# A change to a kernel

A Trainium2 kernel in raw Bass. Each change is traced through the code before it is run; then its result is given, and at the end why.

## The inputs

From the reference program:

~~~python
kernel_name = 'mk_flamingo_gated_d1_seqx_r8_3654a6'
~~~

The reference program's inputs, by name, type and shape:

~~~text
x: float32 [8, 128, 256]
ctx_2048: float32 [8, 128, 256]
g_xattn: float32 [1]
g_ffn: float32 [1]
L0_xattn_w: float32 [256]
L0_xattn_u: float32 [256]
L0_ffn_SU_ug: float32 [256]
L0_ffn_SU_dp: float32 [1024]
L0_ffn_Wscale_ug: float32 [2048]
L0_ffn_Wscale_dp: float32 [256]
L0_ffn_W_up: float32 [1024, 256]
L0_ffn_W_gate: float32 [1024, 256]
L0_ffn_W_down: float32 [256, 1024]
~~~

## The kernel

This version passes the check below.

~~~python
from contextlib import ExitStack
import concourse.bass as bass
from concourse import mybir
F32 = mybir.dt.float32
F32R = mybir.dt.float32r
ALU = mybir.AluOpType
ACT = mybir.ActivationFunctionType
P = 128
NB = 8
C = 256
INTER = 1024
CT = C // P
JT = INTER // P
GB = 2
NG = NB // GB
GT = GB * P
GROUPS = ((0,), (1,), (2,), (3,))
LAST = len(GROUPS) - 1
SLOTS = len(GROUPS) * JT
EPS = 1e-5
C_MAX, C_MIN = 56.0, -50.0
M_NEG, M_POS = 0.45, 0.05
SCALE_DP = INTER ** -0.5
V_W, V_U, V_SUG, V_SDP, V_SUP, V_SGATE, V_WDP, V_GATE = 0, 2, 4, 6, 14, 22, 30, 32
NV = 34
WARM = GT
NBANKS = 4
LAG = 6
TAIL = 3
WHOLE = ()
HELD = (0, 1)
RING = 4
NM = JT // 2
PE_STAGES = {
    -1: [("warm", 9), ("keys", 0), ("warm", 5), ("center", 0), ("w", 0), ("warm", 2), ("x_part", 0), ("w", 1), ("w_rest", 0), ("keys", 1), ("w", 2),
        ("w_rest", 1), ("w", 3), ("y_part", 0), ("w_rest", 2), ("ones", 0), ("w_rest", 3), ("m", 0), ("warm_ug", 2), ("keys", 2)],
    1: [("m", 1)],
    2: [("m", 2)],
    3: [("m", 3), ("fwht", 1)],
    4: [("keys", 3), ("ones", 1)],
    9: [("fwht", 2)],
    12: [("ones", 2)],
    17: [("fwht", 3)],
    19: [("ones", 3)],
}
ACT_STAGES = {
    -1: [("setup", 0), ("own", 0), ("decay", 0), ("keys", 0), ("ratio", 0), ("signs", 0), ("ve1", 1), ("norm1", 1), ("center", 0), ("recip", 0), ("w_hi", 0),
        ("w_hi", 1), ("w_lo", 0), ("w_hi", 2), ("w_lo", 1), ("w_hi", 3), ("keys", 1), ("ve1", 2), ("square", 0), ("ve1", 3), ("w_hi", 4), ("rstd2", 0),
        ("norm1", 2), ("f_hi", 0), ("m_hi", 0), ("w_lo", 2), ("recip", 1), ("w_lo", 3), ("w_hi", 5), ("keys", 2)],
    1: [("m_hi", 1), ("w_hi", 6), ("x_hi", 1)],
    2: [("m_hi", 2), ("w_hi", 7)],
    3: [("m_hi", 3), ("square", 1)],
    4: [("exp_block", (("recip", 2), ("rstd2", 1), ("keys", 3))), ("f_hi", 1)],
    6: [("x_hi", 2)],
    9: [("square", 2)],
    12: [("exp_block", (("rstd2", 2), ("recip", 3))), ("f_hi", 2)],
    15: [("x_hi", 3)],
    17: [("square", 3)],
    19: [("exp_block", (("rstd2", 3),)), ("f_hi", 3)],
}
DVE_STAGES = {
    -1: [("stats1", 0), ("setup_rows", 0), ("norm1", 0), ("setup_shift", 0), ("stats1", 1), ("outs", 0), ("scan_a", 0), ("mix_den", 0),
        ("av", 0), ("scan_av", 0), ("mix_num", 0), ("estimate", 0), ("newton", 0), ("stats1", 2), ("stats1", 3),
        ("scan_a", 1), ("root", 0), ("f_scaled", 0), ("mix_den", 1), ("f_lo", 0), ("m_lo", 0), ("av", 1), ("scan_av", 1), ("mix_num", 1),
        ("estimate", 1), ("newton", 1), ("x1", 1)],
    0: [("scan_a", 2)],
    1: [("mix_den", 2), ("x_lo", 1), ("m_lo", 1)],
    2: [("m_lo", 2)],
    3: [("scan_av", 2), ("m_lo", 3), ("mix_num", 2)],
    4: [("root", 1), ("f_scaled", 1), ("f_lo", 1), ("estimate", 2), ("newton", 2)],
    5: [("x1", 2)],
    6: [("x_lo", 2), ("scan_a", 3)],
    8: [("mix_den", 3), ("scan_av", 3)],
    9: [("mix_num", 3)],
    12: [("root", 2), ("f_scaled", 2), ("f_lo", 2), ("estimate", 3)],
    13: [("newton", 3), ("x1", 3)],
    15: [("x_lo", 3)],
    19: [("root", 3), ("f_scaled", 3), ("f_lo", 3)],
}
POOL_STAGES = {
    -1: [("rstd1", 0), ("rstd1", 1), ("fly", 0), ("fly", 1), ("fly", 2), ("error", 0), ("fly", 3), ("fly", 6), ("rstd1", 2), ("fly", 4), ("rstd1", 3),
        ("fly", 5), ("fly", 7), ("w_lo", 4), ("error", 1), ("w_lo", 5), ("av", 2), ("norm1", 3)],
    1: [("w_lo", 6)],
    2: [("w_lo", 7)],
    3: [("error", 2)],
    5: [("av", 3)],
    6: [("x1_first", 0)],
    8: [("sum", 2)],
    11: [("error", 3)],
    17: [("sum", 3)],
}
def stages(table):
    return [part for q in range(-1, SLOTS) for item in table.get(q, []) for part in (item[1] if item[0] == "exp_block" else (item,))]
def places(table, name):
    return [g for n, g in stages(table) if n == name]
def group(q):
    return q // JT
def width(q):
    return GT * len(GROUPS[group(q)])
FILLS = []
for q in range(-1, SLOTS):
    if q >= 0:
        FILLS += [("up", q)] if width(q) == GT else [("gate", q), ("up", q)]
    FILLS += [item for item in PE_STAGES.get(q, []) if item[0] == "w"]
INDEX = {item: n for n, item in enumerate(FILLS)}
HALVES = [item for item in FILLS if item[0] in ("gate", "up")]
FILLED = {item: n + 1 for n, item in enumerate(HALVES)}
W_HI, M_HI = (places(ACT_STAGES, n) for n in ("w_hi", "m_hi"))
W_FULL, W_REST = (places(PE_STAGES, n) for n in ("w", "w_rest"))
X_HI = places(ACT_STAGES, "x_hi")
M_FULL = places(PE_STAGES, "m")
SHARED = ("norm1", "av", "error", "w_lo", "m_lo", "fly", "x_lo")
ON_DVE = {n: places(DVE_STAGES, n) for n in SHARED}
ON_POOL = {n: places(POOL_STAGES, n) for n in SHARED}
ON_ACT = {n: places(ACT_STAGES, n) for n in SHARED}
def build(nc, x, xt, ct, rows, consts, weights, w_down, out):
    with ExitStack() as stack:
        def sb(name, shape, dt=F32):
            return stack.enter_context(nc.sbuf_tensor(name, shape, dt))
        def bank(name):
            return stack.enter_context(nc.psum_tensor(name, [P, 512], F32))
        def sem(name):
            return stack.enter_context(nc.semaphore(name))
        X = sb("X", [P, NB, C])
        XT = sb("XT", [P, NG, CT, GT])
        V = sb("V", [P, NG, CT, GB, P])
        VR = sb("VR", [1, C])
        HI = sb("HI", [P, 3 * P + NV])
        STEP = sb("STEP", [P, GT])
        STEPR = sb("STEPR", [P, GT], F32R)
        WPLUS = sb("WPLUS", [P, C], F32R)
        TG = sb("TG", [P, 2])
        DEC, SUMU, CUR, RATIO, MPOS, NEGM, OUTS = (sb(n, [P, CT]) for n in ("DEC", "SUMU", "CUR", "RATIO", "MPOS", "NEGM", "OUTS"))
        NHALF = sb("NHALF", [P, GB])
        EPSC = sb("EPSC", [P, 1])
        ONES = sb("ONES", [P, P])
        MEAN, OWN = (sb(n, [P, P], F32R) for n in ("MEAN", "OWN"))
        GG = sb("GG", [P, CT, CT, P], F32R)
        AT = sb("AT", [P, CT, CT, P], F32R)
        D0 = sb("D0", [P, CT, GB, P])
        ALPHA = sb("ALPHA", [P, JT])
        WN = sb("WN", [P, 2, JT, C])
        WTH = sb("WTH", [P, 2, JT, CT, P], F32R)
        WTL = sb("WTL", [P, 2, JT, CT, P], F32R)
        DN = sb("DN", [P, JT, C])
        NI = sb("NI", [P, P], F32R)
        DB = sb("DB", [P, JT, C])
        MH = sb("MH", [P, JT, C], F32R)
        ML = sb("ML", [P, JT, C], F32R)
        BS1 = sb("BS1", [P, NB, 6])
        MV1 = sb("MV1", [P, NB, 2])
        VE1, RS1, NM1, NMR = (sb(n, [P, NB]) for n in ("VE1", "RS1", "NM1", "NMR"))
        EA = sb("EA", [P, NG - len(HELD), CT, GB, P])
        SQ = sb("SQ", [P, CT * GT + 1])
        SP_ = sb("SP_", [P, CT * GT + 1])
        YT = sb("YT", [P, CT, GT])
        DEN, R0 = (sb(n, [P, 2, CT, GB, P]) for n in ("DEN", "R0"))
        XH = sb("XH", [P, CT, GT], F32R)
        XL = sb("XL", [P, CT, GT], F32R)
        FSQ = sb("FSQ", [P, CT, GT])
        FSUM = sb("FSUM", [P, GT])
        RR, RB = (sb(n, [P, GT]) for n in ("RR", "RB"))
        FN = sb("FN", [P, CT, GT])
        FH = sb("FH", [P, NG, CT, GT], F32R)
        FL = sb("FL", [P, NG, CT, GT], F32R)
        S = sb("S", [P, RING * GT])
        H = sb("H", [P, RING * GT])
        HH = sb("HH", [P, JT, 2 * GT], F32R)
        HL = sb("HL", [P, JT, 2 * GT], F32R)
        UG = [bank(f"UG{i}") for i in range(NBANKS)]
        OD = bank("OD")
        KZ = bank("KZ")
        FX = bank("FX")
        VB = bank("VB")
        HAD, NEG, IDENT, VT = HI[:, 0:P], HI[:, P:2 * P], HI[:, 2 * P:3 * P], HI[:, 3 * P:3 * P + NV]
        x_in = [sem(f"x{i}_in") for i in range(3)]
        xt_in = [sem(f"xt{i}_in") for i in range(3)]
        ctx_in = [sem(f"ctx{i}_in") for i in range(3)]
        const_in, row_in, down_in, stored = (sem(n) for n in ("const_in", "row_in", "down_in", "stored"))
        w_in = {(m, h): sem(f"w{m}{h}_in") for m in range(2) for h in range(2)}
        steps_set, plus_clear, pads, d_clear, half, eps_set, ones_set, own_set = (sem(n) for n in (
            "steps_set", "plus_clear", "pads", "d_clear", "half", "eps_set", "ones_set", "own_set"))
        tanh_gate, decay_low, c_ready, m_ready, ratio_ready, decay_set, alpha, outs = (sem(n) for n in (
            "tanh_gate", "decay_low", "c_ready", "m_ready", "ratio_ready", "decay_set", "alpha", "outs"))
        signs, wplus, steps_r, centers, at_ready = (sem(n) for n in (
            "signs", "wplus", "steps_r", "centers", "at_ready"))
        filled, m_full, m_hi, w_full, w_hi, w_left, ni_ready = (sem(n) for n in (
            "filled", "m_full", "m_hi", "w_full", "w_hi", "w_left", "ni_ready"))
        by_dve, by_pool, by_act = ({n: sem(f"{n}_{e}") for n in SHARED} for e in ("dve", "pool", "act"))
        stats1, mv1, ve1, nm1, rstd1, shifted, k_turned, a_ready = (sem(n) for n in (
            "stats1", "mv1", "ve1", "nm1", "rstd1", "shifted", "k_turned", "a_ready"))
        scanned_a, scanned_v, den_ready, av_ready, num_ready = (sem(n) for n in ("scanned_a", "scanned_v", "den_ready", "av_ready", "num_ready"))
        ln_ready, r0_ready, y0_ready, y_ready, y_first = (sem(n) for n in ("ln_ready", "r0_ready", "y0_ready", "y_ready", "y_first"))
        x1_first, x1_ready, x_hi, f_full, squared, summed, v_full, log_ready, rr_ready = (sem(n) for n in (
            "x1_first", "x1_ready", "x_hi", "f_full", "squared", "summed", "v_full", "log_ready", "rr_ready"))
        e_ready, f_scaled, f_hi, f_lo = (sem(n) for n in ("e_ready", "f_scaled", "f_hi", "f_lo"))
        silu_ready, h_ready, h_hi, h_lo, down_full, out_ready = (sem(n) for n in (
            "silu_ready", "h_ready", "h_hi", "h_lo", "down_full", "out_ready"))
        def arrival(g):
            return min(g, 2)
        def total(g, t):
            if g == LAST:
                return (FX, VB)[t][:, 0:GT * len(GROUPS[g])]
            return (OD, KZ)[g % 2][:, t * GT:(t + 1) * GT]
        def fill(item):
            if item[0] == "m":
                return (KZ, KZ, VB, OD)[M_FULL.index(item[1])]
            return UG[INDEX[item] % NBANKS]
        def ring(tile, q):
            n, places = width(q), RING * GT // width(q)
            return tile[:, q % places * n:(q % places + 1) * n]
        def before(q):
            return q - RING
        def gate_part(q):
            return fill(("up", q))[:, 0:GT] if width(q) == GT else fill(("gate", q))[:, :]
        def up_part(q):
            return fill(("up", q))[:, GT:2 * GT] if width(q) == GT else fill(("up", q))[:, :]
        def wait_bank_free(eng, item):
            if item[0] == "m":
                k = M_FULL.index(item[1])
                if k == 0:
                    eng.wait_ge(a_ready, 2)
                elif k == 1:
                    wait_shared(eng, "m_lo", M_FULL[0])
                elif k == 2:
                    eng.wait_ge(a_ready, 3)
                else:
                    eng.wait_ge(x1_ready, 1)
                return
            n = INDEX[item] - NBANKS
            if n >= 0:
                kind, k = FILLS[n]
                if kind == "up":
                    eng.wait_ge(h_ready, k + 1)
                elif kind == "gate":
                    eng.wait_ge(silu_ready, k + 1)
                else:
                    wait_shared(eng, kind + "_lo", k)
        def wait_shared(eng, name, *items):
            for on, done in ((ON_DVE, by_dve), (ON_POOL, by_pool), (ON_ACT, by_act)):
                counts = [on[name].index(n) + 1 for n in items if n in on[name]]
                if counts:
                    eng.wait_ge(done[name], max(counts))
        def w_part(tile, n):
            m, j = n % 2, 2 * (n // 2)
            return tile[:, m, j:j + 2, :, :].rearrange("p j t q -> p (j t q)")
        def n_part(n):
            return WN[:, n % 2, 2 * (n // 2):2 * (n // 2) + 2, :].rearrange("p j c -> p (j c)")
        def m_part(tile, a):
            return tile[:, 2 * a:2 * a + 2, :].rearrange("p j c -> p (j c)")
        def exps(g):
            if g in HELD:
                return OD[:, :].rearrange("p (t b q) -> p t b q", t=CT, b=GB)
            return EA[:, g - len(HELD), :, :, :]
        def values(g):
            if g in HELD:
                return OD[:, :].rearrange("p (t b q) -> p t b q", t=CT, b=GB)
            return V[:, g, :, :, :]
        def states(tile):
            return tile[:, 0:CT * GT].rearrange("p (t b q) -> p t b q", t=CT, b=GB)
        def lanes(tile):
            return tile.rearrange("p t b q -> p (t b) q")
        def normalise(eng, g, done):
            eng.wait_ge(rstd1, g + 1)
            for b in range(GB):
                n = GB * g + b
                i = eng.tensor_scalar(X[:, n, :], X[:, n, :], MV1[:, n, 0:1], RS1[:, n:n + 1], ALU.subtract, ALU.mult)
            i.then_inc(done, 1)
        def multiply_values(eng, g, done):
            eng.wait_ge(ctx_in[arrival(g)], 16)
            if g in HELD:
                eng.wait_ge(den_ready, g + 1)
            else:
                eng.wait_ge(a_ready, g + 1)
            eng.tensor_tensor(lanes(values(g)), lanes(exps(g)), lanes(V[:, g, :, :, :]), ALU.mult).then_inc(done, 1)
        def reciprocal_error(eng, g, done):
            eng.wait_ge(r0_ready, g + 1)
            eng.tensor_tensor(lanes(DEN[:, g % 2, :, :, :]), lanes(DEN[:, g % 2, :, :, :]), lanes(R0[:, g % 2, :, :, :]), ALU.mult).then_inc(done, 1)
        def split_weight(eng, n, done):
            eng.wait_ge(w_hi, W_HI.index(n) + 1)
            src = fill(("w", n))[:, :] if n in W_FULL else n_part(n)
            eng.tensor_tensor(w_part(WTL, n), src, w_part(WTH, n).bitcast(F32), ALU.subtract).then_inc(done, 1)
        def split_x1(eng, g, done):
            eng.wait_ge(x_hi, X_HI.index(g) + 1)
            if X_HI.index(g):
                eng.wait_ge(f_full, g)
            eng.tensor_tensor(XL[:, :, :], XT[:, g, :, :], XH[:, :, :].bitcast(F32), ALU.subtract).then_inc(done, 1)
        def fly(eng, n, done):
            level, h, sign = n // 4, n // 2 % 2, n % 2
            half = slice(h * JT // 2, (h + 1) * JT // 2)
            if level:
                wait_shared(eng, "fly", 2 * h, 2 * h + 1)
                s, d = (a[:, half, :].rearrange("p (two r) c -> p two (r c)", two=2) for a in (DB, DN))
                eng.tensor_tensor(d[:, sign, :], s[:, 0, :], s[:, 1, :], ALU.subtract if sign else ALU.add).then_inc(done, 1)
            else:
                eng.wait_ge(down_in, 16)
                s, d = (a[:, half, :].rearrange("p (i two) c -> p i two c", two=2) for a in (DN, DB))
                eng.tensor_tensor(d[:, :, sign, :], s[:, :, 0, :], s[:, :, 1, :], ALU.subtract if sign else ALU.add).then_inc(done, 1)
        block = stack.enter_context(nc.Block())
        @block.sync
        def _(sp):
            def load_x(i):
                b = slice(GB * i, GB * (i + 1) if i < 2 else NB)
                sp.dma_start(X[:, b, :], x[:, b, :]).then_inc(x_in[i], 16)
            def load_xt(i):
                g = slice(i, i + 1 if i < 2 else NG)
                sp.dma_start(XT[:, g, :, :], xt[:, g, :, :]).then_inc(xt_in[i], 16)
            def load_ctx(i):
                g = slice(i, i + 1 if i < 2 else NG)
                sp.dma_start(V[:, g, :, :, :], ct[:, g, :, :, :]).then_inc(ctx_in[i], 16)
            def load_w(m, h):
                j = slice(h * JT // 2, (h + 1) * JT // 2)
                sp.dma_start(WN[:, m, j, :], weights[:, m, j, :]).then_inc(w_in[m, h], 16)
            load_x(0)
            sp.dma_start(VR[:, :], rows).then_inc(row_in, 16)
            sp.dma_start(HI[:, :], consts).then_inc(const_in, 16)
            load_x(1)
            load_ctx(0)
            sp.dma_start(DN[:, :, :], w_down).then_inc(down_in, 16)
            load_w(0, 0)
            load_xt(0)
            load_w(1, 0)
            load_x(2)
            load_w(0, 1)
            load_w(1, 1)
            load_ctx(1)
            load_xt(1)
            load_ctx(2)
            load_xt(2)
            for g in range(LAST):
                sp.wait_ge(out_ready, CT * (g + 1))
                sp.dma_start(out[:, g, :, :], XT[:, g, :, :]).then_inc(stored, 16)
            for t in range(CT):
                sp.wait_ge(out_ready, CT * LAST + t + 1)
                sp.dma_start(out[:, GROUPS[LAST][0]:NG, t, :], XT[:, GROUPS[LAST][0]:NG, t, :]).then_inc(stored, 16)
            sp.wait_ge(stored, 16 * (LAST + CT))
        @block.gpsimd
        def _(pool):
            pool.memset(ONES[:, :], 1.0 / C).then_inc(ones_set, 1)
            pool.memset(WPLUS[:, :].bitcast(F32), 0.0).then_inc(plus_clear, 1)
            pool.iota(STEP[:, :].rearrange("p (b q) -> p b q", b=GB), [[0, GB], [-1, P]], 0, 0, allow_small_or_imprecise_dtypes=True).then_inc(steps_set, 1)
            pool.wait_ge(steps_set, 1)
            pool.tensor_copy(STEPR[:, :], STEP[:, :]).then_inc(steps_r, 1)
            pool.memset(D0[:, :, :, :], 0.0).then_inc(d_clear, 1)
            pool.memset(NHALF[:, :], -0.5).then_inc(half, 1)
            pool.memset(MEAN[:, :].bitcast(F32), -1.0 / C).then_inc(ones_set, 1)
            pool.memset(SQ[:, 0:1], 0.0).then_inc(pads, 1)
            pool.memset(SP_[:, 0:1], 0.0).then_inc(pads, 1)
            pool.memset(EPSC[:, :], EPS * C).then_inc(eps_set, 1)
            def stage(name, g):
                if name == "rstd1":
                    pool.wait_ge(half, 1)
                    pool.wait_ge(ve1, g + 1)
                    pool.tensor_tensor(RS1[:, GB * g:GB * (g + 1)], VE1[:, GB * g:GB * (g + 1)], NHALF[:, :], ALU.pow).then_inc(rstd1, 1)
                elif name == "fly":
                    fly(pool, g, by_pool["fly"])
                elif name == "x1_first":
                    pool.wait_ge(f_full, 1)
                    pool.tensor_tensor(XT[:, 0, :, :], XT[:, 0, :, :], YT[:, :, :], ALU.add).then_inc(x1_first, 1)
                elif name == "norm1":
                    normalise(pool, g, by_pool["norm1"])
                elif name == "w_lo":
                    split_weight(pool, g, by_pool["w_lo"])
                elif name == "av":
                    multiply_values(pool, g, by_pool["av"])
                elif name == "error":
                    reciprocal_error(pool, g, by_pool["error"])
                elif name == "x_lo":
                    split_x1(pool, g, by_pool["x_lo"])
                elif name == "sum":
                    pool.wait_ge(squared, CT + g)
                    if g > 2:
                        pool.wait_ge(v_full, g)
                    pool.tensor_tensor(FSUM[:, :], FSQ[:, 0, :], FSQ[:, 1, :], ALU.add).then_inc(summed, 1)
            for q in range(-1, SLOTS):
                if q >= 0:
                    n = width(q)
                    pool.wait_ge(h_hi, q + 1)
                    pool.tensor_tensor(HL[:, q % JT, 0:n], ring(H, q), HH[:, q % JT, 0:n].bitcast(F32), ALU.subtract).then_inc(h_lo, 1)
                for name, g in POOL_STAGES.get(q, []):
                    stage(name, g)
        @block.scalar
        def _(act):
            def stage(name, g):
                if name == "setup":
                    act.preload_act_table_set("exp_and_others")
                    act.wait_ge(const_in, 16)
                    act.activation(TG[:, 0:1], VT[:, V_GATE:V_GATE + 1], ACT.Tanh, scale=-1.0).then_inc(tanh_gate, 1)
                    act.activation(TG[:, 1:2], VT[:, V_GATE + 1:V_GATE + 2], ACT.Tanh).then_inc(tanh_gate, 1)
                    act.preload_act_table_set("natural_log_exp_and_others")
                elif name == "decay":
                    act.wait_ge(d_clear, 1)
                    act.wait_ge(decay_low, 1)
                    for t in range(CT):
                        act.activation(D0[:, t, :, 1:P], D0[:, t, :, 1:P], ACT.Exp, bias=DEC[:, t:t + 1]).then_inc(decay_set, 1)
                elif name == "ratio":
                    act.wait_ge(c_ready, 2)
                    act.activation(RATIO[:, :], CUR[:, :], ACT.Exp).then_inc(ratio_ready, 1)
                elif name == "own":
                    act.wait_ge(const_in, 16)
                    act.activation(OWN[:, :], IDENT, ACT.Copy, bias=-1.0 / C).then_inc(own_set, 1)
                    act.activation(NI[:, :], IDENT, ACT.Copy, scale=-1.0).then_inc(ni_ready, 1)
                elif name == "signs":
                    act.wait_ge(const_in, 16)
                    for o in range(CT):
                        for t in range(CT):
                            act.activation(GG[:, o, t, :], NEG if o and t else HAD, ACT.Copy, scale=VT[:, V_SUG + t:V_SUG + t + 1]).then_inc(signs, 1)
                elif name == "center":
                    act.wait_ge(centers, 1)
                    act.activation(AT[:, :, :, :].rearrange("p o t q -> p t o q"), FX[:, :].rearrange("p (t o q) -> p t o q", t=CT, o=CT),
                                   ACT.Copy).then_inc(at_ready, 1)
                elif name == "ve1":
                    act.wait_ge(mv1, g + 1)
                    part = slice(GB * g, GB * (g + 1))
                    if g > 1:
                        act.activation(VE1[:, part], MV1[:, part, 1], ACT.Copy, bias=EPS).then_inc(ve1, 1)
                    if g in ON_ACT["norm1"]:
                        act.activation(NM1[:, part], MV1[:, part, 0], ACT.Copy, scale=-1.0).then_inc(nm1, 1)
                elif name == "norm1":
                    act.wait_ge(rstd1, g + 1)
                    act.wait_ge(nm1, ON_ACT["norm1"].index(g) + 1)
                    for n in range(GB * g, GB * (g + 1)):
                        act.activation(NMR[:, n:n + 1], NM1[:, n:n + 1], ACT.Copy, scale=RS1[:, n:n + 1]).then_inc(shifted, 1)
                    for b in range(GB):
                        n = GB * g + b
                        act.wait_ge(shifted, GB * ON_ACT["norm1"].index(g) + b + 1)
                        i = act.activation(X[:, n, :], X[:, n, :], ACT.Identity, scale=RS1[:, n:n + 1], bias=NMR[:, n:n + 1])
                    i.then_inc(by_act["norm1"], 1)
                elif name == "keys":
                    act.wait_ge(k_turned, g + 1)
                    if g == 0:
                        act.wait_ge(m_ready, 2)
                    elif g in HELD:
                        act.wait_ge(y_first, CT)
                    for t in range(CT):
                        i = act.activation(exps(g)[:, t, :, :], (VB if g == 2 else KZ)[:, t * GT:(t + 1) * GT].rearrange("p (b q) -> p b q", b=GB),
                                           ACT.Exp, bias=NEGM[:, t:t + 1])
                    i.then_inc(a_ready, 1)
                elif name == "recip":
                    act.wait_ge(den_ready, g + 1)
                    if g > 1:
                        act.wait_ge(y0_ready, g - 1)
                        wait_shared(act, "error", g - 2)
                    act.activation(R0[:, g % 2, :, :, :], DEN[:, g % 2, :, :, :], ACT.Ln).then_inc(ln_ready, 1)
                    act.wait_ge(ln_ready, g + 1)
                    act.activation(R0[:, g % 2, :, :, :], R0[:, g % 2, :, :, :], ACT.Exp, scale=-1.0).then_inc(r0_ready, 1)
                elif name == "exp_block":
                    act.preload_act_table_set("natural_log_exp_and_others")
                    for part in g:
                        stage(*part)
                    act.preload_act_table_set("silu_and_others")
                elif name == "w_hi":
                    if g in W_FULL:
                        act.wait_ge(w_full, W_FULL.index(g) + 1)
                        src = fill(("w", g))[:, :]
                    else:
                        act.wait_ge(w_in[g % 2, 1], 16)
                        src = n_part(g)
                    act.activation(w_part(WTH, g), src, ACT.Copy).then_inc(w_hi, 1)
                elif name == "w_lo":
                    act.wait_ge(w_left, W_REST.index(g) + 1)
                    act.activation(w_part(WTL, g), fill(("w", g))[:, :], ACT.Copy).then_inc(by_act["w_lo"], 1)
                elif name == "m_hi":
                    act.wait_ge(m_full, M_FULL.index(g) + 1)
                    act.activation(m_part(MH, g), fill(("m", g))[:, :], ACT.Copy).then_inc(m_hi, 1)
                elif name == "x_hi":
                    act.wait_ge(x1_ready, g)
                    if X_HI.index(g):
                        act.wait_ge(f_full, g)
                    act.activation(XH[:, :, :], XT[:, g, :, :], ACT.Copy).then_inc(x_hi, 1)
                elif name == "square":
                    act.wait_ge(f_full, g + 1)
                    if g > 2:
                        act.wait_ge(summed, g - 2)
                    elif g:
                        act.wait_ge(v_full, g)
                    fx = FX[:, :].rearrange("p (t n) -> p t n", t=CT)
                    if g:
                        act.activation(FSQ[:, :, :], fx, ACT.Square).then_inc(squared, 1)
                    else:
                        for t in range(CT):
                            act.activation(FSQ[:, t, :], fx[:, t, :], ACT.Square).then_inc(squared, 1)
                elif name == "rstd2":
                    act.wait_ge(v_full, g + 1)
                    if g == 0:
                        act.wait_ge(eps_set, 1)
                    act.activation(RR[:, :], VB[:, 0:GT], ACT.Ln, bias=EPSC[:, 0:1]).then_inc(log_ready, 1)
                    act.wait_ge(log_ready, g + 1)
                    if g:
                        act.wait_ge(e_ready, 3 * g)
                    act.activation(RR[:, :], RR[:, :], ACT.Exp, scale=-0.5).then_inc(rr_ready, 1)
                elif name == "f_hi":
                    for t in range(CT):
                        act.wait_ge(f_scaled, CT * g + t + 1)
                        act.activation(FH[:, g, t, :], FN[:, t, :], ACT.Copy).then_inc(f_hi, 1)
            def hi(q):
                n = width(q)
                act.wait_ge(h_ready, q + 1)
                act.activation(HH[:, q % JT, 0:n], ring(H, q), ACT.Copy).then_inc(h_hi, 1)
            def gate(q):
                j = q % JT
                if q == 0:
                    act.preload_act_table_set("silu_and_others")
                if before(q) >= 0:
                    act.wait_ge(h_ready, before(q) + 1)
                act.wait_ge(filled, FILLED["up" if width(q) == GT else "gate", q])
                act.activation(ring(S, q), gate_part(q), ACT.Silu, scale=VT[:, V_SGATE + j:V_SGATE + j + 1]).then_inc(silu_ready, 1)
                if q:
                    hi(q - 1)
            for q in range(-1, SLOTS):
                if q >= 0:
                    gate(q)
                for name, g in ACT_STAGES.get(q, []):
                    stage(name, g)
            hi(SLOTS - 1)
        @block.vector
        def _(dve):
            def setup_rows():
                dve.wait_ge(row_in, 16)
                dve.wait_ge(plus_clear, 1)
                dve.tensor_scalar(WPLUS[0:1, :], VR[:, :], 0.0, None, ALU.max).then_inc(wplus, 1)
                dve.wait_ge(wplus, 1)
                dve.scalar_tensor_tensor(out=WPLUS[32:33, :], in0=VR[:, :], scalar=0.0, in1=WPLUS[0:1, :].bitcast(F32),
                                         op0=ALU.max, op1=ALU.subtract).then_inc(wplus, 1)
                dve.wait_ge(const_in, 16)
                dve.tensor_scalar(DEC[:, :], VT[:, V_W:V_W + CT], 0.0, None, ALU.min).then_inc(decay_low, 1)
            def setup_shift():
                dve.wait_ge(const_in, 16)
                dve.scalar_tensor_tensor(out=SUMU[:, :], in0=VT[:, V_W:V_W + CT], scalar=0.0, in1=VT[:, V_U:V_U + CT],
                                         op0=ALU.max, op1=ALU.add).then_inc(c_ready, 1)
                dve.wait_ge(c_ready, 1)
                dve.tensor_scalar(CUR[:, :], SUMU[:, :], C_MAX, C_MIN, ALU.min, ALU.max).then_inc(c_ready, 1)
                dve.wait_ge(c_ready, 2)
                dve.tensor_scalar(MPOS[:, :], CUR[:, :], 0.0, -M_POS, ALU.max, ALU.mult).then_inc(m_ready, 1)
                dve.wait_ge(m_ready, 1)
                dve.scalar_tensor_tensor(out=NEGM[:, :], in0=CUR[:, :], scalar=-M_NEG, in1=MPOS[:, :], op0=ALU.mult, op1=ALU.add).then_inc(m_ready, 1)
            def scan(tile, g, steps, done):
                dve.tensor_tensor_scan(tile[:, 1:CT * GT + 1], D0[:, :, :, :].rearrange("p t b q -> p (t b q)"), steps,
                                       0.0, ALU.mult, ALU.add).then_inc(done, 1)
                dve.wait_ge(done, 2 * g + 1)
                dve.memset(tile[:, P:CT * GT:P], 0.0).then_inc(done, 1)
            def stage(name, g):
                if name == "setup_rows":
                    setup_rows()
                elif name == "setup_shift":
                    setup_shift()
                elif name == "outs":
                    dve.wait_ge(const_in, 16)
                    dve.scalar_tensor_tensor(out=ALPHA[:, :], in0=VT[:, V_SUP:V_SUP + JT], scalar=SCALE_DP, in1=VT[:, V_SDP:V_SDP + JT],
                                             op0=ALU.mult, op1=ALU.mult).then_inc(alpha, 1)
                    dve.wait_ge(const_in, 16)
                    dve.wait_ge(tanh_gate, 2)
                    dve.tensor_scalar(OUTS[:, :], VT[:, V_WDP:V_WDP + CT], TG[:, 1:2], None, ALU.mult).then_inc(outs, 1)
                elif name == "stats1":
                    dve.wait_ge(x_in[arrival(g)], 16)
                    part = slice(GB * g, GB * (g + 1))
                    for n in range(GB * g, GB * (g + 1)):
                        dve.bn_stats(BS1[:, n, :], X[:, n, :]).then_inc(stats1, 1)
                    dve.wait_ge(stats1, (g + 1) * GB)
                    for n in range(GB * g, GB * (g + 1)):
                        i = dve.bn_aggr(MV1[:, n, :], BS1[:, n, :])
                    i.then_inc(mv1, 1)
                    if g < 2:
                        dve.wait_ge(mv1, g + 1)
                        dve.tensor_scalar(VE1[:, part], MV1[:, part, 1], EPS, None, ALU.add).then_inc(ve1, 1)
                elif name == "norm1":
                    normalise(dve, g, by_dve["norm1"])
                elif name == "av":
                    multiply_values(dve, g, by_dve["av"])
                elif name == "scan_a":
                    dve.wait_ge(decay_set, CT)
                    dve.wait_ge(pads, 2)
                    if g:
                        dve.wait_ge(den_ready, g)
                    dve.wait_ge(a_ready, g + 1)
                    scan(SQ, g, OD[:, :] if g in HELD else EA[:, g - len(HELD), :, :, :].rearrange("p t b q -> p (t b q)"), scanned_a)
                elif name == "scan_av":
                    if g:
                        dve.wait_ge(num_ready, g)
                    wait_shared(dve, "av", g)
                    scan(SP_, g, OD[:, :] if g in HELD else V[:, g, :, :, :].rearrange("p t b q -> p (t b q)"), scanned_v)
                elif name == "mix_den":
                    if g == 0:
                        dve.wait_ge(ratio_ready, 1)
                    elif g == 2:
                        dve.wait_ge(y_first, CT)
                    elif g > 2:
                        dve.wait_ge(y_ready, g - 2)
                    dve.wait_ge(scanned_a, 2 * g + 2)
                    for t in range(CT):
                        i = dve.scalar_tensor_tensor(out=DEN[:, g % 2, t, :, :], in0=exps(g)[:, t, :, :], scalar=RATIO[:, t:t + 1],
                                                     in1=states(SQ)[:, t, :, :], op0=ALU.mult, op1=ALU.add)
                    i.then_inc(den_ready, 1)
                elif name == "mix_num":
                    dve.wait_ge(scanned_v, 2 * g + 2)
                    num = values(g)
                    for t in range(CT):
                        i = dve.scalar_tensor_tensor(out=num[:, t, :, :], in0=num[:, t, :, :], scalar=RATIO[:, t:t + 1],
                                                     in1=states(SP_)[:, t, :, :], op0=ALU.mult, op1=ALU.add)
                    i.then_inc(num_ready, 1)
                elif name == "error":
                    reciprocal_error(dve, g, by_dve["error"])
                elif name == "estimate":
                    dve.wait_ge(r0_ready, g + 1)
                    dve.wait_ge(num_ready, g + 1)
                    if g:
                        dve.tensor_tensor(lanes(values(g)), lanes(values(g)), lanes(R0[:, g % 2, :, :, :]), ALU.mult).then_inc(y0_ready, 1)
                    else:
                        dve.wait_ge(tanh_gate, 1)
                        dve.scalar_tensor_tensor(out=lanes(values(g)), in0=lanes(values(g)), scalar=TG[:, 0:1], in1=lanes(R0[:, g % 2, :, :, :]),
                                                 op0=ALU.mult, op1=ALU.mult).then_inc(y0_ready, 1)
                elif name == "newton":
                    wait_shared(dve, "error", g)
                    dve.wait_ge(y0_ready, g + 1)
                    if g:
                        dve.scalar_tensor_tensor(out=lanes(values(g)), in0=lanes(DEN[:, g % 2, :, :, :]), scalar=2.0, in1=lanes(values(g)),
                                                 op0=ALU.subtract, op1=ALU.mult).then_inc(y_ready, 1)
                    else:
                        for t in range(CT):
                            dve.scalar_tensor_tensor(out=YT[:, t, :].rearrange("p (b q) -> p b q", b=GB), in0=DEN[:, 0, t, :, :], scalar=2.0,
                                                     in1=values(g)[:, t, :, :], op0=ALU.subtract, op1=ALU.mult).then_inc(y_first, 1)
                elif name == "x1":
                    dve.wait_ge(y_ready, g)
                    dve.wait_ge(tanh_gate, 1)
                    dve.wait_ge(xt_in[arrival(g)], 16)
                    xg = XT[:, g, :, :].rearrange("p t (b q) -> p (t b) q", q=P)
                    dve.scalar_tensor_tensor(out=xg, in0=lanes(values(g)), scalar=TG[:, 0:1], in1=xg, op0=ALU.mult, op1=ALU.add).then_inc(x1_ready, 1)
                elif name == "x_lo":
                    split_x1(dve, g, by_dve["x_lo"])
                elif name == "root":
                    var = VB[:, 0:GT]
                    dve.wait_ge(rr_ready, g + 1)
                    dve.scalar_tensor_tensor(out=var, in0=var, scalar=EPS * C, in1=RR[:, :], op0=ALU.add, op1=ALU.mult).then_inc(e_ready, 1)
                    dve.wait_ge(e_ready, 3 * g + 1)
                    dve.tensor_tensor(var, var, RR[:, :], ALU.mult).then_inc(e_ready, 1)
                    dve.wait_ge(e_ready, 3 * g + 2)
                    dve.scalar_tensor_tensor(out=RB[:, :], in0=var, scalar=3.0, in1=RR[:, :], op0=ALU.subtract, op1=ALU.mult).then_inc(e_ready, 1)
                elif name == "f_scaled":
                    dve.wait_ge(e_ready, 3 * g + 3)
                    if g:
                        dve.wait_ge(f_hi, CT * g)
                        dve.wait_ge(f_lo, g)
                    for t in range(CT):
                        dve.scalar_tensor_tensor(out=FN[:, t, :], in0=FX[:, t * GT:(t + 1) * GT], scalar=-0.5, in1=RB[:, :],
                                                 op0=ALU.mult, op1=ALU.mult).then_inc(f_scaled, 1)
                elif name == "f_lo":
                    dve.wait_ge(f_hi, CT * (g + 1))
                    dve.tensor_tensor(FL[:, g, :, :], FN[:, :, :], FH[:, g, :, :].bitcast(F32), ALU.subtract).then_inc(f_lo, 1)
                elif name == "fly":
                    fly(dve, g, by_dve["fly"])
                elif name == "w_lo":
                    split_weight(dve, g, by_dve["w_lo"])
                elif name == "m_lo":
                    dve.wait_ge(m_hi, M_HI.index(g) + 1)
                    dve.tensor_tensor(m_part(ML, g), fill(("m", g))[:, :], m_part(MH, g).bitcast(F32), ALU.subtract).then_inc(by_dve["m_lo"], 1)
            def out_of(g, t):
                xg = XT[:, GROUPS[g][0]:GROUPS[g][-1] + 1, t, :]
                dve.wait_ge(down_full, g + 1 if g < LAST else LAST + 1 + t)
                if g == 0:
                    dve.wait_ge(x1_first, 1)
                dve.scalar_tensor_tensor(out=xg, in0=total(g, t).rearrange("p (g n) -> p g n", n=GT), scalar=OUTS[:, t:t + 1], in1=xg,
                                         op0=ALU.mult, op1=ALU.add).then_inc(out_ready, 1)
            def hidden(q):
                j, n = q % JT, width(q)
                dve.wait_ge(silu_ready, q + 1)
                if n > GT:
                    dve.wait_ge(filled, FILLED["up", q])
                if q == 0:
                    dve.wait_ge(alpha, 1)
                    dve.wait_ge(outs, 1)
                if before(q) >= 0:
                    dve.wait_ge(h_lo, before(q) + 1)
                dve.scalar_tensor_tensor(out=ring(H, q), in0=ring(S, q), scalar=ALPHA[:, j:j + 1], in1=up_part(q),
                                         op0=ALU.mult, op1=ALU.mult).then_inc(h_ready, 1)
            for q in range(-1, SLOTS):
                if q >= 0:
                    hidden(q)
                if q >= JT + LAG and (q - LAG) % JT == 0:
                    for t in range(CT):
                        out_of((q - LAG) // JT - 1, t)
                for name, g in DVE_STAGES.get(q, []):
                    stage(name, g)
            for t in range(CT):
                out_of(LAST, t)
        @block.tensor
        def _(pe):
            def stage(name, g):
                if name in ("warm", "warm_ug"):
                    pe.wait_ge(ones_set, 1)
                    if name == "warm_ug":
                        wait_shared(pe, "w_lo", 1)
                    for _ in range(g):
                        pe.matmul((VB if name == "warm" else UG[1])[:, 0:WARM].rearrange("p (k q) -> p k q", q=P), ONES[:, :], ONES[:, :].unsqueeze(1).broadcast_to([P, WARM // P, P]),
                                  start=True, stop=True)
                elif name == "keys":
                    if g == 0:
                        pe.wait_ge(const_in, 16)
                    else:
                        pe.wait_ge(a_ready, g)
                    if g == 2:
                        pe.wait_ge(e_ready, 3)
                    elif g == 3:
                        wait_shared(pe, "m_lo", M_FULL[1])
                    keys = VB if g == 2 else KZ
                    wait_shared(pe, "norm1", g)
                    for t in range(CT):
                        for b in range(GB):
                            pe.matmul(keys[:, t * GT + b * P:t * GT + (b + 1) * P], X[:, GB * g + b, t * P:(t + 1) * P], IDENT, is_transpose=True,
                                      start=(t == 0 and b == 0), stop=False, skip_group_check=True)
                    if g == 0:
                        pe.wait_ge(wplus, 2)
                        pe.wait_ge(steps_r, 1)
                    for t in range(CT):
                        i = pe.matmul(keys[:, t * GT:(t + 1) * GT], WPLUS[:, t * P:(t + 1) * P], STEPR[:, :], start=False, stop=True, skip_group_check=True)
                    i.then_inc(k_turned, 1)
                elif name == "center":
                    pe.wait_ge(signs, CT * CT)
                    pe.wait_ge(own_set, 1)
                    pe.wait_ge(ones_set, 2)
                    for t in range(CT):
                        for n in range(CT):
                            i = pe.matmul(FX[:, t * GT:(t + 1) * GT].rearrange("p (o q) -> p o q", o=CT), (OWN if n == t else MEAN)[:, :], GG[:, :, n, :],
                                          start=(t == n == 0), stop=(n == CT - 1), skip_group_check=True)
                    i.then_inc(centers, 1)
                elif name in ("x_part", "y_part"):
                    if name == "x_part":
                        pe.wait_ge(at_ready, 1)
                        pe.wait_ge(xt_in[0], 16)
                    for t in range(CT):
                        if name == "y_part":
                            pe.wait_ge(y_first, t + 1)
                        for o in range(CT):
                            i = pe.matmul(FX[:, o * GT:(o + 1) * GT], AT[:, o, t, :].bitcast(F32), XT[:, 0, t, :] if name == "x_part" else YT[:, t, :],
                                          start=(name == "x_part" and o == t == 0), stop=(name == "y_part" and t == CT - 1), skip_group_check=True)
                    if name == "y_part":
                        i.then_inc(f_full, 1)
                elif name == "m":
                    item = ("m", g)
                    wait_bank_free(pe, item)
                    wait_shared(pe, "fly", *(4 + 2 * i + g % 2 for i in range(2)))
                    pe.wait_ge(const_in, 16)
                    for i in range(2):
                        had = NEG if i and g // 2 else HAD
                        n = 4 * i + 2 * (g % 2)
                        a = pe.matmul(fill(item)[:, :], had, DN[:, n:n + 2, :].rearrange("p j c -> p (j c)"), start=(i == 0), stop=(i == 1), skip_group_check=True)
                    a.then_inc(m_full, 1)
                elif name == "w":
                    item, m, j = ("w", g), g % 2, 2 * (g // 2)
                    wait_bank_free(pe, item)
                    pe.wait_ge(const_in, 16)
                    pe.wait_ge(w_in[m, j // NM], 16)
                    for k in range(2 * CT):
                        i = pe.matmul(fill(item)[:, k * P:(k + 1) * P], WN[:, m, j + k // CT, k % CT * P:(k % CT + 1) * P], IDENT, is_transpose=True,
                                      start=(k == 0), stop=False, skip_group_check=True)
                    i.then_inc(w_full, 1)
                elif name == "w_rest":
                    pe.wait_ge(w_hi, W_HI.index(g) + 1)
                    pe.wait_ge(ni_ready, 1)
                    pe.matmul(fill(("w", g))[:, :], NI[:, :], w_part(WTH, g), start=False, stop=True, skip_group_check=True).then_inc(w_left, 1)
                elif name == "fwht":
                    pe.wait_ge(f_scaled, CT * g)
                    if g in WHOLE:
                        pe.wait_ge(x1_ready, g)
                        for t in range(CT):
                            for o in range(CT):
                                i = pe.matmul(FX[:, o * GT:(o + 1) * GT], AT[:, o, t, :].bitcast(F32), XT[:, g, t, :],
                                              start=(o == t == 0), stop=(t == CT - 1), skip_group_check=True)
                    else:
                        pe.wait_ge(x_hi, X_HI.index(g) + 1)
                        for n, part in enumerate((XH, XL)):
                            if n:
                                wait_shared(pe, "x_lo", g)
                            for o in range(CT):
                                for t in range(CT):
                                    i = pe.matmul(FX[:, o * GT:(o + 1) * GT], AT[:, o, t, :], part[:, t, :],
                                                  start=(n == o == t == 0), stop=(n == 1 and t == CT - 1), skip_group_check=True)
                    i.then_inc(f_full, 1)
                elif name == "ones":
                    if g == 1:
                        pe.wait_ge(squared, CT + 1)
                        wait_shared(pe, "m_lo", M_FULL[2])
                        for t in range(CT):
                            i = pe.matmul(VB[:, 0:GT], ONES[:, :], FSQ[:, t, :], start=(t == 0), stop=(t == CT - 1))
                    elif g:
                        pe.wait_ge(e_ready, 3 * g)
                        pe.wait_ge(summed, g - 1)
                        i = pe.matmul(VB[:, 0:GT], ONES[:, :], FSUM[:, :], start=True, stop=True)
                    else:
                        pe.wait_ge(ones_set, 2)
                        for t in range(CT):
                            pe.wait_ge(squared, t + 1)
                            i = pe.matmul(VB[:, 0:GT], ONES[:, :], FSQ[:, t, :], start=(t == 0), stop=(t == CT - 1))
                    i.then_inc(v_full, 1)
            def up(q):
                g, j = divmod(q, JT)
                n = width(q)
                chunks = slice(GROUPS[g][0], GROUPS[g][-1] + 1)
                if n == GT:
                    wait_bank_free(pe, ("up", q))
                else:
                    wait_bank_free(pe, ("gate", q))
                fresh = g == 0 and j % 2 == 0
                if fresh:
                    pe.wait_ge(w_hi, max(W_HI.index(j), W_HI.index(j + 1)) + 1)
                def product(m, w, f, t, start, stop):
                    dst = gate_part(q) if m == 0 else up_part(q)
                    return pe.matmul(dst.rearrange("p (g n) -> p g n", n=GT), w[:, m, j, t, :], f[:, chunks, t, :],
                                     start=start, stop=stop, skip_group_check=True)
                if n == GT:
                    for t in range(CT):
                        if j == 0:
                            pe.wait_ge(f_hi, CT * GROUPS[g][-1] + t + 1)
                        for m in range(2):
                            product(m, WTH, FH, t, t == m == 0, False)
                    if fresh:
                        wait_shared(pe, "w_lo", j, j + 1)
                    for m in range(2):
                        for t in range(CT):
                            product(m, WTL, FH, t, False, False)
                    if j == 0:
                        pe.wait_ge(f_lo, GROUPS[g][-1] + 1)
                    for m in range(2):
                        for t in range(CT):
                            a = product(m, WTH, FL, t, False, t == CT - 1)
                    a.then_inc(filled, 1)
                else:
                    for m in range(2):
                        if m:
                            wait_bank_free(pe, ("up", q))
                        if j == 0 and m == 0:
                            pe.wait_ge(f_hi, CT * (GROUPS[g][-1] + 1))
                        for w, f in ((WTH, FH), (WTL, FH), (WTH, FL)):
                            if j == 0 and m == 0 and f is FL:
                                pe.wait_ge(f_lo, GROUPS[g][-1] + 1)
                            for t in range(CT):
                                a = product(m, w, f, t, w is WTH and f is FH and t == 0, f is FL and t == CT - 1)
                        a.then_inc(filled, 1)
            def down_part(q, t):
                g, j = divmod(q, JT)
                n = width(q)
                for k, (m, h) in enumerate(((MH, HH), (ML, HH), (MH, HL))):
                    a = pe.matmul(total(g, t), m[:, j, t * P:(t + 1) * P], h[:, j, 0:n],
                                  start=(j == 0 and k == 0 and (t == 0 or g == LAST)), stop=(j == JT - 1 and k == 2), skip_group_check=True)
                if j == JT - 1 and (t == CT - 1 or g == LAST):
                    a.then_inc(down_full, 1)
            def down(q):
                g, j = divmod(q, JT)
                pe.wait_ge(h_lo, q + 1)
                if q < JT and j % 2 == 0:
                    wait_shared(pe, "m_lo", j // 2)
                for t in range(CT):
                    if j == 0 and (t == 0 or g == LAST):
                        user = g - 2
                        if g == LAST:
                            if t == 0:
                                pe.wait_ge(f_scaled, CT * NG)
                            else:
                                pe.wait_ge(e_ready, 3 * NG)
                        elif user >= 0:
                            pe.wait_ge(out_ready, CT * (user + 1))
                        elif user == -1:
                            pe.wait_ge(a_ready, NG)
                        else:
                            wait_shared(pe, "m_lo", M_FULL[3])
                    down_part(q, t)
            for q in range(-1, SLOTS):
                if q >= 0:
                    up(q)
                if q >= LAG:
                    down(q - LAG)
                for name, g in PE_STAGES.get(q, []):
                    stage(name, g)
            for q in range(SLOTS - LAG, SLOTS - 1):
                pe.wait_ge(h_lo, q + 1)
                down_part(q, 0)
            for q in range(SLOTS - LAG, SLOTS - LAG + TAIL):
                down_part(q, 1)
            pe.wait_ge(h_lo, SLOTS)
            down_part(SLOTS - 1, 0)
            for q in range(SLOTS - LAG + TAIL, SLOTS):
                down_part(q, 1)
def hadamard(n):
    import numpy as np
    h = np.ones((1, 1), np.float32)
    while h.shape[0] < n:
        h = np.block([[h, h], [h, -h]])
    return h
def kernel(**inputs):
    import concourse.bacc as bacc
    import numpy as np
    from concourse.bass_utils import run_bass_kernel_spmd
    def turned(a):
        return np.ascontiguousarray(np.asarray(a).reshape(NG, GB, P, CT, P).transpose(4, 0, 3, 1, 2).reshape(P, NG, CT, GT))
    flat = ("L0_xattn_w", "L0_xattn_u", "L0_ffn_SU_ug", "L0_ffn_SU_dp", "L0_ffn_Wscale_ug", "L0_ffn_Wscale_dp")
    columns = np.concatenate([np.asarray(inputs[n]) for n in flat]).reshape(V_GATE, P).T
    gates = np.concatenate([np.asarray(inputs["g_xattn"]), np.asarray(inputs["g_ffn"])])
    weights = np.stack([np.asarray(inputs["L0_ffn_W_gate"]), np.asarray(inputs["L0_ffn_W_up"])])
    halves = weights.reshape(2, 2, NM, P, C)
    arrays = {
        "x": np.ascontiguousarray(np.asarray(inputs["x"]).transpose(1, 0, 2)),
        "xt": turned(inputs["x"]),
        "ct": turned(inputs["ctx_2048"]).reshape(P, NG, CT, GB, P),
        "rows": np.ascontiguousarray(np.asarray(inputs["L0_xattn_w"]).reshape(1, C)),
        "consts": np.ascontiguousarray(np.concatenate([hadamard(P), -hadamard(P), np.eye(P, dtype=np.float32), columns, np.broadcast_to(gates, (P, 2))], axis=1)),
        "weights": np.ascontiguousarray(np.concatenate([
            halves[:, 0].transpose(2, 0, 1, 3), halves[:, 1].reshape(2, NM, P, CT, P).transpose(4, 0, 1, 3, 2).reshape(P, 2, NM, C)], axis=2)),
        "w_down": np.ascontiguousarray(np.asarray(inputs["L0_ffn_W_down"]).reshape(C, JT, P).transpose(2, 1, 0)),
    }
    nc = bacc.Bacc("TRN2", target_bir_lowering=False, num_devices=1)
    arrays = {f"in_{n}": a for n, a in arrays.items()}
    args = [nc.dram_tensor(n, a.shape, F32, kind="ExternalInput").ap() for n, a in arrays.items()]
    out = nc.dram_tensor("out_0", (P, NG, CT, GT), F32, kind="ExternalOutput").ap()
    build(nc, *args, out)
    got = run_bass_kernel_spmd(nc, [arrays], core_ids=[0]).results[0]["out_0"]
    return np.ascontiguousarray(got.reshape(P, NG, CT, GB, P).transpose(1, 3, 4, 2, 0).reshape(NB, P, C))
~~~

## The check

Each version is built for the chip and then run in the instruction-level simulator with its race detector on. The run must end, and the outputs must be finite and agree with the reference within bounds. A version can fail by a data race, a semaphore race, a deadlock, NaN or inf, wrong values, a read of memory that it has not written, or a refusal by the build. The simulator fills memory that was never written with NaN and refuses most reads of bytes that still belong to an earlier tile.

## Change 1, to the kernel above

~~~diff
--- before.py
+++ after.py
@@ -174,6 +174,7 @@
         VB = bank("VB")
         HAD, NEG, IDENT, VT = HI[:, 0:P], HI[:, P:2 * P], HI[:, 2 * P:3 * P], HI[:, 3 * P:3 * P + NV]
         x_in = [sem(f"x{i}_in") for i in range(3)]
+        x_first = [sem(f"x_first{b}") for b in range(GB)]
         xt_in = [sem(f"xt{i}_in") for i in range(3)]
         ctx_in = [sem(f"ctx{i}_in") for i in range(3)]
         const_in, row_in, down_in, stored = (sem(n) for n in ("const_in", "row_in", "down_in", "stored"))
@@ -311,7 +312,8 @@
             def load_w(m, h):
                 j = slice(h * JT // 2, (h + 1) * JT // 2)
                 sp.dma_start(WN[:, m, j, :], weights[:, m, j, :]).then_inc(w_in[m, h], 16)
-            load_x(0)
+            for b in range(GB):
+                sp.dma_start(X[:, b, :], x[:, b, :]).then_inc(x_first[b], 16)
             sp.dma_start(VR[:, :], rows).then_inc(row_in, 16)
             sp.dma_start(HI[:, :], consts).then_inc(const_in, 16)
             load_x(1)
@@ -552,9 +554,9 @@
                     dve.wait_ge(tanh_gate, 2)
                     dve.tensor_scalar(OUTS[:, :], VT[:, V_WDP:V_WDP + CT], TG[:, 1:2], None, ALU.mult).then_inc(outs, 1)
                 elif name == "stats1":
-                    dve.wait_ge(x_in[arrival(g)], 16)
                     part = slice(GB * g, GB * (g + 1))
                     for n in range(GB * g, GB * (g + 1)):
+                        dve.wait_ge(x_in[arrival(g)] if g else x_first[n], 16)
                         dve.bn_stats(BS1[:, n, :], X[:, n, :]).then_inc(stats1, 1)
                     dve.wait_ge(stats1, (g + 1) * GB)
                     for n in range(GB * g, GB * (g + 1)):
~~~

### Trace

1. The diff, hunk by hunk.
   - Hunk 1 adds `x_first`, a list of GB = 2 semaphores named `x_first0` and `x_first1`.
   - Hunk 2 replaces `load_x(0)`, which wrote `X[:, 0:2, :]` and incremented `x_in[0]`, with two DMAs. They write `X[:, 0, :]` and `X[:, 1, :]`, and each adds 16 to its own `x_first[b]`.
   - Hunk 3 moves the wait of `stats1` on the Vector engine into the block loop. It is `x_first[n]` for g = 0 and `x_in[arrival(g)]` otherwise.

2. Hunk 1: do names or counts clash? The Python name `x_first` is new; `x1_first` and `y_first` are different variables. The semaphore names `x_first0` and `x_first1` equal neither `x0_in` nor `x1_first`. Counting the declarations: 9 for x, xt and ctx, 4 for constants, rows, down and store, 4 for `w_in`, then 8, 8, 5, 7, 21 (SHARED times three engines), 8, 5, 5, 9, 4 and 6. That is 103, so 105 after the change. The Trainium skill's overview gives 256 per NeuronCore. Room remains.

3. Hunk 2: are the new transfers legal and complete? `X` is [128, 8, 256] and `x` in DRAM is the same shape after the host transpose `(1, 0, 2)`. With an integer b, both sides become [128, 256] fp32, the same 128 KiB block. Partitions stay in dim 0 and the last dim is contiguous, 1 KiB per partition. For b = 0 and b = 1 the bytes are blocks 0 and 1, together exactly the old slice `GB * 0 : GB * 1`. `load_x(1)` still writes blocks 2 to 3 and `load_x(2)` writes 4 to 7. No destination byte is written twice by these loads.

4. Could the two DMAs meet each other's wait? The Trainium skill's DMA page says that DMAs are not ordered by sharing a queue, that only the full 16 means the data has landed, and that two transfers in flight on one semaphore can satisfy a wait early. Here each transfer has its own semaphore, raised once from 0 to 16. `x_first[0] >= 16` can only be met by block 0, and `x_first[1] >= 16` only by block 1. This closes both an early pass and a mixed count.

5. Does anything still wait on `x_in[0]`, which now never rises? The only wait on `x_in` is in `stats1`. `arrival(g) = min(g, 2)` gives 0 only for g = 0, and the conditional selects `x_first[n]` there. For g = 1, 2, 3 it selects `x_in[1]`, `x_in[2]`, `x_in[2]`, all still raised by `load_x(1)` and `load_x(2)`. `x_in[0]` is left idle, with no waiter to hang.

6. Hunk 3 by hand.
   - g = 0: n = 0 waits for `x_first[0]`, then `bn_stats` reads `X[:, 0, :]`; n = 1 waits for `x_first[1]`, then reads `X[:, 1, :]`. Index n stays within 0 to 1.
   - g = 1: n = 2 and 3 both wait `x_in[1] >= 16`; the second is already true.
   - g = 3: n = 6 and 7 wait `x_in[2] >= 16`, which covers blocks 4 to 7.
   - `stats1` still reaches 2, 4, 6, 8, matching `dve.wait_ge(stats1, (g + 1) * GB)`, and `mv1` rises once per group.

   No read precedes its block.

7. Do other accesses of group 0 in `X` depend on the removed wait? `("norm1", 0)` is in DVE_STAGES, and `normalise` rewrites blocks 0 and 1 after `rstd1 >= 1`. Pool raises `rstd1` after `ve1 >= 1`, which the Vector engine raises after `mv1 >= 1`; the `bn_aggr` instructions come after `stats1 >= 2`, hence after both `bn_stats`, and these after both DMA semaphores. So the in-place write follows both loads and both reads. The `keys` transposes on TensorE wait through `wait_shared(pe, "norm1", 0)`, so they sit after that write as well.

8. Could the moved wait deadlock? The sync queue issues both new DMAs first with no wait in front, so they need nothing from the Vector engine. The later loads in the queue have no waits either; the first wait there is `out_ready`, for stores. The Vector engine's first stage is `("stats1", 0)`, and it only waits longer for block 1, while nothing it had done earlier is held back. The chain to `rstd1` then runs as before.

9. Values: the same bytes feed the same `bn_stats` and `bn_aggr`, so the arithmetic is unchanged. No tile or bank is added.

10. Weighing: no fault was found. The riskiest new access is `bn_stats` of `X[:, 1, :]`, which is closed by `dve.wait_ge(x_in[arrival(g)] if g else x_first[n], 16)` with n = 1 against its private DMA increment. The forecast is a pass.

Verdict before the run: it passes the check (chance of passing: 97 in 100).

### Result

The version passed the check. It also gave the right result on a Trainium2 chip.

## Why change 1 passed

A near version failed with a semaphore race:

~~~text
SemaphoreRace: DVE (I-551) waits for semaphore $100 x0_in >= 16, which can be met by SP (I-52) (incremented it to 16) and also by SP (I-53) (incremented it to 32): on hardware the wait may pass after either.
~~~

From that version to this one:

~~~diff
--- before.py
+++ after.py
@@ -175,4 +175,5 @@
         HAD, NEG, IDENT, VT = HI[:, 0:P], HI[:, P:2 * P], HI[:, 2 * P:3 * P], HI[:, 3 * P:3 * P + NV]
         x_in = [sem(f"x{i}_in") for i in range(3)]
+        x_first = [sem(f"x_first{b}") for b in range(GB)]
         xt_in = [sem(f"xt{i}_in") for i in range(3)]
         ctx_in = [sem(f"ctx{i}_in") for i in range(3)]
@@ -313,5 +314,5 @@
                 sp.dma_start(WN[:, m, j, :], weights[:, m, j, :]).then_inc(w_in[m, h], 16)
             for b in range(GB):
-                sp.dma_start(X[:, b, :], x[:, b, :]).then_inc(x_in[0], 16)
+                sp.dma_start(X[:, b, :], x[:, b, :]).then_inc(x_first[b], 16)
             sp.dma_start(VR[:, :], rows).then_inc(row_in, 16)
             sp.dma_start(HI[:, :], consts).then_inc(const_in, 16)
@@ -556,5 +557,5 @@
                     part = slice(GB * g, GB * (g + 1))
                     for n in range(GB * g, GB * (g + 1)):
-                        dve.wait_ge(x_in[arrival(g)], 16 if g else 16 * (n + 1))
+                        dve.wait_ge(x_in[arrival(g)] if g else x_first[n], 16)
                         dve.bn_stats(BS1[:, n, :], X[:, n, :]).then_inc(stats1, 1)
                     dve.wait_ge(stats1, (g + 1) * GB)
~~~

The riskiest place is the pair of loads for blocks 0 and 1. Both are issued back to back on the sync queue, and each is read by its own `bn_stats`. The line that keeps this right is `dve.wait_ge(x_in[arrival(g)] if g else x_first[n], 16)`. It works together with `.then_inc(x_first[b], 16)`, because each semaphore has one increment and therefore one way to reach 16.

The near version put both loads on `x_in[0]` and waited for `16 * (n + 1)`. Its message says that the wait `x0_in >= 16` "can be met by" SP I-52 and also by SP I-53. The threshold 16 belongs to the n = 0 wait, so DVE I-551 is likely the wait in front of the `bn_stats` of `X[:, 0, :]`. The two SP instructions are likely the loads of blocks 0 and 1.

The deciding rule comes from the Trainium skill's DMA page, and the message agrees with it. Engines finish independently, so early completions of a second DMA can fill the first one's count, and each in-flight buffer that is waited for on its own needs its own semaphore.

In the original kernel a single `load_x(0)` raised `x_in[0]` once, so this ambiguity did not exist there. After the change nothing waits on `x_in[0]`, since only g = 0 selected it.

The trace in hindsight. The forecast was right. Step 4 decided it: one semaphore per transfer, raised once to 16, which is the property the near version lacked. Step 5 closed the other real risk, a leftover wait on `x_in[0]`. The recount of semaphores gives 103 declared and 105 after the change, as step 2 says. The stage order, the `stats1` values 2, 4, 6, 8 and the chain to `rstd1` also hold.

No step rested on left-out lines. The pass settles in the simulator that the new waits are ordered and do not hang; the separate chip run also gave the right result.

To carry over. When one load is split into several that are in flight together and each part is consumed on its own, check that every part has its own semaphore, because a lower threshold on a shared one does not tell which part has landed. Check also that no wait on the old semaphore remains.
